# A change to a kernel

A Trainium2 kernel in raw Bass. Each change is traced through the code before it is run; then its result is given, and at the end why.

## The inputs

From the reference program:

~~~python
kernel_name = 'mk_decoder_preln_d1_seqx_r4_866df9'
~~~

The reference program's inputs, by name, type and shape:

~~~text
x: float32 [16, 256, 256]
ctx_1024: float32 [16, 256, 256]
L0_attn_ln1_w: float32 [256]
L0_attn_Wq: float32 [256, 256]
L0_attn_Wk: float32 [256, 256]
L0_attn_Wv: float32 [256, 256]
L0_attn_rel_bias: float32 [32, 16]
L0_attn_scale: float32 [16]
L0_attn_Wo: float32 [256, 256]
L0_attn_ln2_w: float32 [256]
L0_attn_W1: float32 [256, 1024]
L0_attn_W2: float32 [1024, 256]
L0_xattn_Wq: float32 [256, 256]
L0_xattn_Wk: float32 [256, 256]
L0_xattn_Wv: float32 [256, 256]
L0_xattn_Wo: float32 [256, 256]
L0_xattn_lambda_param: float32 []
L0_xattn_ln1_g: float32 [256]
L0_xattn_ln1_b: float32 [256]
L0_xattn_ln2_g: float32 [256]
L0_xattn_ln2_b: float32 [256]
L0_xattn_ffn_w1: float32 [256, 1024]
L0_xattn_ffn_b1: float32 [1024]
L0_xattn_ffn_w2: float32 [1024, 256]
L0_xattn_ffn_b2: float32 [256]
L0_ffn_scale: float32 [256]
L0_ffn_centroids: float32 [8, 256]
L0_ffn_up_w: float32 [8, 256, 1024]
L0_ffn_down_w: float32 [8, 512, 256]
~~~

## The kernel

This version passes the check below. Parts that the changes do not touch are left out, as marked.

~~~python
from contextlib import ExitStack
import numpy as np
import concourse.bass as bass
import concourse.mybir as mybir
F32 = mybir.dt.float32
F32R = mybir.dt.float32r
F16 = mybir.dt.float16
BF16 = mybir.dt.bfloat16
I32 = mybir.dt.int32
U32 = mybir.dt.uint32
ALU = mybir.AluOpType
ACT = mybir.ActivationFunctionType
AX_X = mybir.AxisListType.X
P = 128
B, S, D = 16, 256, 256
T = S // P
C = D // P
H0, D0 = 16, 16
H1, D1 = 8, 32
HID = 1024
J = HID // P
E = 8
EH = 512
EJ = EH // P
BUCKETS = 32
NT = B * T
TILES_MAX = NT + E - 1
SHARED = 23040
QUARTERS = 4
ROUTE_IN_TILE = 25
ROUTE_EXPERTS = ROUTE_IN_TILE + QUARTERS + 3
ROUTE_ALL = ROUTE_EXPERTS + 6
RN_STEPS = 15
SCOLS = S + P + 1
GROUP = 4
TOP_BANKS = (3, 7)
COPIES = P // H0
NPA, NPB = 8, 6
def a_s(*heads):
    return ("score", "A", heads)
def b_s(*heads):
    return ("score", "B", heads)
PLAN = [a_s(0, 1), a_s(2, 3), ("lengths", "C", 0), ("out", "D", 0), ("out", "D", 1), ("rows", "C", 0)]
# ... lines 44 to 49 left out
    def add(banks, jobs):
        out.extend((job, banks[n % len(banks)]) for n, job in enumerate(jobs))
# ... lines 52 to 75 left out
UNSIGNALLED = ("A.o0", "A.o1", "B.o0", "B.o1")
BANKS, BANK_OF = {}, {}
# ... lines 78 to 80 left out
SPLIT = ("w11", "w01", "w02",)
SPLIT_FROM = 3
PHASES = [(0, 1, "P"), (1, 1, "PA"), (2, 1, "PAB"), (3, 1, "PABD"), (4, B - 4, "PABDC"), (B, 1, "ABDC"),
          (B + 1, 1, "BDC"), (B + 2, 1, "DC"), (B + 3, 1, "C")]
class Turn:
    def __init__(self, phase, k):
        self.first, self.count, self.stages = PHASES[phase]
        self.phase, self.k = phase, k
    def batch(self, stage):
        return self.k + (self.first - "PABDC".index(stage))
    def _before(self, job, counted):
        bank = [j for j in BANKS[BANK_OF[job]] if counted(j)]
        before = sum(n * sum(j[0] in st for j in bank) for _, n, st in PHASES[:self.phase])
        mine = [j for j in bank if j[0] in self.stages]
        return self.k * len(mine) + (before + mine.index(job))
    def used(self, job):
        return self._before(job, lambda j: True)
    def signalled(self, job):
        return self._before(job, lambda j: j not in UNSIGNALLED)
def build(nc, d):
    ctx = ExitStack()
    with ctx:
        _build(nc, d, ctx)
def _build(nc, d, ctx):
    def sem(name):
        return ctx.enter_context(nc.semaphore(name))
    def sbuf(stack, name, shape, dt=F32):
        return stack.enter_context(nc.sbuf_tensor(name, shape, dt))
    LONE = (mybir.EngineType.Pool, mybir.EngineType.SP)
    s_passed = {e: sem(f"waits_passed_{n}") for n, e in enumerate(LONE + (mybir.EngineType.DVE,))}
    def wait(eng, s, value, lone=False):
        if isinstance(value, int):
            if value > 0:
                eng.wait_ge(s, value)
            return
        eng.wait_ge(s, value)
        if lone or eng.engine in LONE:
            eng.sem_inc(s_passed[eng.engine], 1)
    toep = nc.dram_tensor("toep", (H0, P, 3 * P), F32, kind="Internal")
    rows_x = nc.dram_tensor("rows_x", (B * S, D), F32, kind="Internal")
    rows_skip = nc.dram_tensor("rows_skip", (B * S, D), F32, kind="Internal")
    hi_of = {name: nc.dram_tensor(f"rounded_{name}", (P, C * HID), F32, kind="Internal") for name in SPLIT}
    low_of = {name: nc.dram_tensor(f"low_{name}", (P, C * HID), F32, kind="Internal") for name in SPLIT}
    bank = [ctx.enter_context(nc.psum_tensor(f"bank{n}", [P, 512], F32)) for n in range(8)]
    bank_full = [sem(f"bank_full{n}") for n in range(8)]
    bank_free = [sem(f"bank_free{n}") for n in range(8)]
    def claim(pe, turn, job):
        wait(pe, bank_free[BANK_OF[job]], turn.used(job))
        return bank[BANK_OF[job]]
    def full(eng, turn, job):
        wait(eng, bank_full[BANK_OF[job]], turn.signalled(job) + 1)
        return bank[BANK_OF[job]]
    def taken(eng, turn, job, lone=False):
        wait(eng, bank_free[BANK_OF[job]], turn.used(job) + 1, lone)
    def f_sem(job):
        return bank_full[BANK_OF[job]]
    def e_sem(job):
        return bank_free[BANK_OF[job]]
    ident = sbuf(ctx, "ident", [P, P])
# ... lines 140 to 167 left out
        at = [first]
        def carve(name, shape, dt=F32):
            n = int(np.prod(shape[1:]))
            place[name] = at[0]
            words = n if dt not in (F16, BF16) else n // 2
            start = at[0]
            at[0] += -(-words // 8) * 8
            assert at[0] <= SHARED, f"{name} finds no room"
            view = shared[0:shape[0], start:start + words]
            if dt != F32:
                view = view.bitcast(dt)
            dims = "abcd"[:len(shape) - 1]
            return view.rearrange(f"p ({' '.join(dims)}) -> p {' '.join(dims)}", **dict(zip(dims, shape[1:])))
# ... lines 181 to 234 left out
    def doubles(stack, sizes, wanted):
        made, at = {}, 0
        for name, words in sizes:
            if name not in wanted:
                sbuf(stack, f"under_{name}", [P, words])
                continue
            alias, shape = wanted[name]
            made[alias] = sbuf(stack, alias, shape, F32R)
            if words > C * HID and name != "made0":
                sbuf(stack, f"above_{name}", [P, words - int(np.prod(shape[1:]))])
        return made
# ... lines 246 to 258 left out
    def in_a(name, shape, dt=F32):
        words = int(np.prod(shape[1:])) // (2 if dt == F16 else 1)
        in_pa.append((name, words))
        return sbuf(pa, name, shape, dt)
# ... lines 263 to 293 left out
    def flat(ap):
        return ap.rearrange("p a b -> p (a b)")
# ... lines 296 to 305 left out
    PER_BATCH = {
# ... lines 307 to 316 left out
    def after(eng, name, batch, n=None, lone=False):
        per = PER_BATCH[name]
        wait(eng, sig[name], batch * per + (per if n is None else n), lone)
# ... lines 320 to 322 left out
    def bc(ap, n):
        return ap.unsqueeze(len(ap.shape)).to_broadcast(list(ap.shape) + [n])
    def over_t(ap):
        return ap.unsqueeze(1).to_broadcast([P, T, D])
    def tok(t):
        return slice(t * P, (t + 1) * P)
    block = ctx.enter_context(nc.Block())
    ctx.enter_context(nc.allow_non_contiguous_dma(reason="a few vectors laid over partitions, once"))
    def w_view(ap):
        return ap.rearrange("(c p) n -> p c n", p=P)
    def on_all(ap):
        return ap.rearrange("(o n) -> o n", o=1).to_broadcast([P, ap.shape[0]])
    bias_loads = [(onehot, d["bucket_onehot"]), (relb[:], d["L0_attn_rel_bias"])]
# ... lines 336 to 359 left out
    BIAS_LOADED, ALL_LOADED, QK_LOADED, V_LOADED, A_LOADED, LATER_LOADED = (
        16 * len(loads) for loads in (bias_loads, setup_loads, qk_loads, v_loads, a_loads, later_loads))
    CONSTS = 9
# ... lines 363 to 365 left out
    def of_batch(tiles, b):
        one = tiles[b:b + 1] if isinstance(b, int) else tiles[bass.ds(b, 1)]
        return one.rearrange("o p t n -> (o p) t n")
    def each(eng, body, skip=0):
        for phase, (_, count, _) in list(enumerate(PHASES))[skip:]:
            if count == 1:
                body(Turn(phase, 0))
            else:
                with eng.Fori(0, count) as k:
                    body(Turn(phase, k))
# ... lines 376 to 394 left out
    down = sbuf(ctx, "down", [P, E, EJ, D])
    m_xhi = sbuf(ctx, "m_xhi", [P, 2, C, P], F32R)
    m_xlow = sbuf(ctx, "m_xlow", [P, 2, C, P], F32R)
    UP_HI_END = E * C * 2 * EH - 5 * C * S
# ... lines 399 to 401 left out
    m_row = moe("m_row", [P, 2, 2, 1], U32)
    m_token = moe("m_token", [P, 2, 1], U32)
    m_in = moe("m_in", [P, 2, D])
    m_skip = moe("m_skip", [P, 2, D])
    m_sg = moe("m_sg", [P, 2, EH])
    m_h = moe("m_h", [P, 2, EH])
    m_hT = moe("m_hT", [P, 2, EJ, P])
    m_out = moe("m_out", [P, 2, D])
# ... lines 410 to 434 left out
    BY_TILE = {"m_loaded": 16, "m_skip": 16, "m_row": 1, "m_x": 1, "m_xT": 1, "m_xl": 1, "m_up": 1, "m_silu": 1,
               "m_h": 1, "m_ht": 1, "m_hT": 1, "m_down": 1, "m_out": 1, "m_stored": 16}
    mig = [{name: sem(f"{name}{u}") for name in BY_TILE} for u in range(2)]
    def after_tile(eng, name, k, u, n=1):
        wait(eng, mig[u][name], (k + n) * BY_TILE[name])
    def phase1_over(eng):
        after(eng, "c_expert", B - 1)
        after(eng, "c_rows", B - 1)
        after(eng, "c_stored", B - 1)
    PAIRS = (TILES_MAX - 1) // 2
    H_BANK, DOWN_BANK = (6, 2), (7, 4)
    def tile_steps(eng, body):
        body(0, 2, 2, 2)
        with eng.Fori(0, PAIRS - 3) as k:
            body(k + 1, 2, 2, 2)
        body(PAIRS - 2, 2, 2, TILES_MAX - 2 * PAIRS)
        body(PAIRS - 1, 2, TILES_MAX - 2 * PAIRS, 0)
        if TILES_MAX > 2 * PAIRS:
            body(PAIRS, 1, 0, 0)
    @block.sync
    def _(sp):
        for dst, src in bias_loads:
            sp.dma_start(dst, src).then_inc(s_bias, 16)
        sp.dma_start(x_in[:], of_batch(x_tiles, 0)).then_inc(sig["a_loaded"], 16)
        for dst, src in setup_loads:
            sp.dma_start(dst, src).then_inc(s_setup_dma, 16)
        for dst, src in qk_loads:
            sp.dma_start(dst, src).then_inc(s_qk, 16)
# ... lines 463 to 475 left out
        def load_experts():
            after(sp, "b_xl", B - 1)
            for e in range(E):
                sp.dma_start(up[:, e], w_view(d["L0_ffn_up_w"][e])).then_inc(s_up[e], 16)
                sp.dma_start(down[:, e], w_view(d["L0_ffn_down_w"][e])).then_inc(s_wmoe, 16)
        def turn(it):
            if it.first == B + 1:
                load_experts()
            if it.first == SPLIT_FROM:
# ... lines 485 to 487 left out
                for name in SPLIT:
                    sp.dma_start(flat(weight_hi[name][:]).bitcast(F32), hi_of[name].ap()).then_inc(s_round[name], 16)
            if "P" in it.stages and it.first > 0:
                b = it.batch("P")
# ... lines 492 to 498 left out
            if it.first == SPLIT_FROM - 1:
                for n, name in enumerate(SPLIT):
                    sp.wait_ge(s_hi, n + 1)
                    sp.dma_start(hi_of[name].ap(), made_low[n % 2].bitcast(F32)).then_inc(s_hi_out[name], 16)
                    sp.wait_ge(s_low, n + 1)
                    sp.dma_start(low_of[name].ap(), made_low[n % 2].bitcast(F32)).then_inc(s_low_out[name], 16)
            if "A" in it.stages and it.first >= SPLIT_FROM:
                full(sp, it, f"A.s{H0 - 1}")
                sp.dma_start(flat(w01_low[:]).bitcast(F32), low_of["w01"].ap()).then_inc(s_low_in["w01"], 16)
                after(sp, "a_p_used", it.batch("A"))
                sp.dma_start(flat(w02_low[:]).bitcast(F32), low_of["w02"].ap()).then_inc(s_low_in["w02"], 16)
            if "B" in it.stages:
                after(sp, "b_p_used", it.batch("B"))
                if it.first == SPLIT_FROM - 1:
                    sp.wait_ge(s_low_out["w11"], 16)
                sp.dma_start(flat(w11_low[:]).bitcast(F32), low_of["w11"].ap()).then_inc(s_low_in["w11"], 16)
            if "C" in it.stages:
                b = it.batch("C")
# ... lines 517 to 521 left out
    def _(act):
        copy = nc.scalar.copy
# ... lines 524 to 527 left out
        def copy_tops(rounds):
            for n in rounds:
                act.wait_ge(s_top_full, n + 1)
                pair = bias_max[n // 4][:, 2 * (n % 4):2 * (n % 4) + 2]
                copy(pair, bank[TOP_BANKS[n % 2]][:].rearrange("p (h s) -> p h s", s=S)).then_inc(s_top, 1)
        copy_tops(range(4))
        def bias_exp():
            for q in range(H0 // GROUP):
                act.wait_ge(s_eb, 2 * q + 2)
                part = eb[:, GROUP * q:GROUP * q + GROUP, 0:S + P]
                nc.scalar.activation(part, part, ACT.Exp).then_inc(s_exp, 1)
        def round_aside(which):
            for n in which:
                if n == 0:
                    act.wait_ge(s_w, 4 * C + 3)
                if n == 2:
                    act.wait_ge(s_low_out[SPLIT[0]], 16)
                copy(made_low[n % 2], flat(weight[SPLIT[n]][:])).then_inc(s_hi, 1)
        def round_up_weights(which):
            for e in which:
                act.wait_ge(s_up[e], 16)
                copy(flat(up_hi[:, e]), flat(up[:, e])).then_inc(s_up_hi, 1)
        def evacuate(it, job, dst, view=None):
            src = full(act, it, job)[:]
            copy(dst, src if view is None else view(src)).then_inc(e_sem(job), 1)
        def turn(it):
            A, Bb, Dd, Cc = (st in it.stages for st in "ABDC")
            a, b, dd, c = (it.batch(st) for st in "ABDC")
            def scaled_rows():
                after(act, "c_norms", c)
                for t in range(T):
                    after(act, "c_xs", c, t + 1)
                    nc.scalar.activation(c_rows[:, t, 0:D], c_rows[:, t, 0:D], ACT.Copy, scale=c_sc[:, 6, t:t + 1]
                                         ).then_inc(sig["c_rows"], 1)
# ... lines 562 to 565 left out
            if Dd:
                copy(flat(d_qT_hi[:]), full(act, it, "D.q")[:]).then_inc(sig["d_qhi"], 1)
            if it.first == B + 2:
                after(act, "x1_kept", B - 1)
# ... lines 570 to 577 left out
            def high(job, dst):
                ps = full(act, it, job)
                copy(dst[:].rearrange("p c s -> p (c s)"), ps[:]).then_inc(sig["b_hi"], 1)
# ... lines 581 to 583 left out
            def hidden(n):
                ps = full(act, it, f"D.h{n}")
                nc.scalar.activation(b_hT[:, 2 * n], ps[:, 0:S], ACT.Relu, bias=b11[:, 2 * n:2 * n + 1])
                nc.scalar.activation(b_hT[:, 2 * n + 1], ps[:, S:], ACT.Relu,
                                     bias=b11[:, 2 * n + 1:2 * n + 2]).then_inc(e_sem(f"D.h{n}"), 1)
# ... lines 589 to 611 left out
            if A:
                if not isinstance(a, int) or a > 0:
                    after(act, "b_mv", a - 1)
                copy(x_keep[:], x_in[:]).then_inc(sig["a_kept"], 1)
                if it.first == 1:
                    bias_exp()
# ... lines 618 to 655 left out
            if Bb:
                if Dd:
                    after(act, "x1_kept2", dd)
                copy(x1_keep[:], x1[:]).then_inc(sig["x1_kept"], 1)
            if Cc:
                for t in range(T):
# ... lines 662 to 670 left out
            if A and it.first >= SPLIT_FROM:
                copy(flat(a_zT_hi[:]), full(act, it, "A.z")[:]).then_inc(sig["a_zhi"], 1)
            elif A:
                evacuate(it, "A.z", a_xnT[:].rearrange("p c s -> p (c s)"))
            if A:
# ... lines 676 to 679 left out
                for n in range(4):
                    ps = full(act, it, f"A.h{n}")
                    dst = flat(a_hT[:, 2 * n:2 * n + 2])
                    if it.first >= SPLIT_FROM:
                        nc.scalar.activation(flat(a_hT_hi[:, 2 * n:2 * n + 2]), ps[:], ACT.Relu).then_inc(sig["a_hhi"], 1)
                    else:
                        nc.scalar.activation(dst, ps[:], ACT.Relu).then_inc(e_sem(f"A.h{n}"), 1)
# ... lines 687 to 692 left out
                for t in range(T):
                    nc.scalar.activation(a_xl[:, t], x_in[:, t], ACT.Identity, scale=a_sc[:, 1, t:t + 1],
                                         bias=a_sc[:, 7, t:t + 1]).then_inc(sig["a_xl"], 1)
        each(act, turn)
        act.wait_ge(s_iota, 8)
        act.wait_ge(s_route, ROUTE_IN_TILE)
        nc.scalar.activation(number[:, :, 1], in_tile[:], ACT.Copy, scale=io_p[:, 0:1]).then_inc(s_numbered, 1)
        def transposed(k, u):
            after_tile(act, "m_x", k, u)
            copy(flat(m_xhi[:, u]), bank[u][:, 0:C * P]).then_inc(mig[u]["m_xT"], 1)
        def step(k, n, nxt, nxt2):
            for u in range(n):
                after_tile(act, "m_up", k, u)
                nc.scalar.activation(m_sg[:, u], bank[3 + 2 * u][:], ACT.Silu).then_inc(mig[u]["m_silu"], 1)
                after_tile(act, "m_ht", k, u)
                copy(m_hT[:, u].rearrange("p j s -> p (j s)"), bank[H_BANK[u]][:]).then_inc(mig[u]["m_hT"], 1)
            for u in range(nxt):
                transposed(k + 1, u)
        transposed(0, 0)
        transposed(0, 1)
        tile_steps(act, step)
    @block.gpsimd
    def _(pool):
        done = [0]
        def const(ins):
            ins.then_inc(s_const, 1)
            done[0] += 1
# ... lines 720 to 744 left out
        def power(out, in_, name):
            pool.tensor_tensor(out, in_, mhalf[:, 0:out.shape[-1]], ALU.pow).then_inc(sig[name], 1)
# ... lines 747 to 771 left out
        def layer(mv, rs, name, batch, eps):
            pool.tensor_scalar(rs[:, 0], mv[:, :, 1], eps, None, ALU.add).then_inc(sig[name], 1)
            after(pool, name, batch, 1)
            power(rs[:, 1], rs[:, 0], name)
# ... lines 776 to 826 left out
        for io, pattern, base, by_partition in (
                (io_e, [[1, E]], 0, 0), (io_t, [[P, NT]], 0, 0), (io_i, [[1, TILES_MAX]], 0, 0), (io_n, [[1, NT]], 0, 0),
                (io_r, [[1, P]], 0, 0), (io_p, [[1, 1]], 1, 1)):
            pool.iota(io[:], pattern=pattern, base=base, channel_multiplier=by_partition,
                      allow_small_or_imprecise_dtypes=True).then_inc(s_iota, 1)
        pool.memset(ones_nt[:], 1.0).then_inc(s_iota, 1)
        pool.affine_select(out=tri[:], in_=ones[:], compare_op=ALU.is_gt, fill=0.0, base=0, pattern=[[1, P]],
# ... lines 834 to 836 left out
        pool.tensor_tensor(number[:, :, 0], in_tile[:], io_n[:].unsqueeze(2).to_broadcast([P, NT, TILES_MAX]),
                           ALU.mult).then_inc(s_numbered, 1)
        def gather(dst, src, rows, name, u):
            pool.indirect_dma_start(out=dst[:, u], out_offset=None, in_=src.ap(),
                                    in_offset=bass.IndirectOffsetOnAxis(ap=rows, axis=0)
                                    ).then_inc(mig[u][name], 16)
        pool.wait_ge(s_route, ROUTE_ALL)
        for u in range(2):
            gather(m_in, rows_x, sorted_row[:, u:u + 1], "m_loaded", u)
        for u in range(2):
            gather(m_skip, rows_skip, sorted_row[:, u:u + 1], "m_skip", u)
        for u in range(2):
            after_tile(pool, "m_x", 0, u)
            gather(m_in, rows_x, sorted_row[:, 2 + u:3 + u], "m_loaded", u)
        def step(k, n, nxt, nxt2):
            for u in range(nxt2):
                after_tile(pool, "m_x", k + 1, u)
                after_tile(pool, "m_row", k, u)
                gather(m_in, rows_x, m_row[:, 0, u], "m_loaded", u)
            for u in range(n):
                after_tile(pool, "m_out", k, u)
                pool.indirect_dma_start(
                    out=d["out"], out_offset=bass.IndirectOffsetOnAxis(ap=m_token[:, u], axis=0),
                    in_=m_out[:, u], in_offset=None, bounds_check=B * S - 1, oob_is_err=False,
                ).then_inc(mig[u]["m_stored"], 16)
                if u < nxt:
                    gather(m_skip, rows_skip, m_row[:, 1, u], "m_skip", u)
        tile_steps(pool, step)
        for u in range(2):
            pool.wait_ge(mig[u]["m_stored"], 16 * ((TILES_MAX + 1 - u) // 2))
    @block.vector
    def _(dve):
        tt, ts = dve.tensor_tensor, dve.tensor_scalar
        def scale_rows(w, n, loaded, value):
            dve.wait_ge(loaded, value)
            for c in range(C):
                ts(w[:, c], w[:, c], ln0[:, n, c:c + 1], None, ALU.mult).then_inc(s_w, 1)
        def scale_b_weights():
            dve.wait_ge(s_later, LATER_LOADED)
            ts(w1q[:], w1q[:], float(D1) ** -0.5, None, ALU.mult).then_inc(s_w, 1)
            dve.wait_ge(s_lam, 4)
            ts(w1o[:], w1o[:], lam[:, 0:1], None, ALU.mult).then_inc(s_w, 1)
        def fold_gain():
            dve.wait_ge(s_fold, 1)
            tt(b11[:], bank[0][:, 0:J], b11[:], ALU.add).then_inc(s_w, 1)
            for c in range(C):
                ts(w11[:, c], w11[:, c], gain1[:, 0, c:c + 1], None, ALU.mult).then_inc(s_w, 1)
        def subtract_maxima():
            for q in range(H0 // GROUP):
                if q % 2 == 0:
                    dve.wait_ge((s_tp, s_tp2)[q // 2], 16 * T)
                dve.wait_ge(s_top, 2 * q + 2)
                heads = slice(GROUP * q, GROUP * q + GROUP)
                top = bias_max[q // 2][:, GROUP * (q % 2):GROUP * (q % 2) + GROUP]
                tt(eb[:, heads, S:S + P], eb[:, heads, P:S], top[:, :, 0:P], ALU.subtract).then_inc(s_eb, 1)
                dve.wait_ge(s_eb, 2 * q + 1)
                tt(eb[:, heads, 0:S], eb[:, heads, 0:S], top, ALU.subtract).then_inc(s_eb, 1)
        def low_parts(which):
            for n in which:
                dve.wait_ge(s_hi, n + 1)
                dve.wait_ge(s_hi_out[SPLIT[n]], 16)
                tt(made_low[n % 2], flat(weight[SPLIT[n]][:]), made_low[n % 2].bitcast(F32), ALU.subtract).then_inc(s_low, 1)
        def rest_of_up(halves):
            for n in halves:
                e, c_ = n // C, n % C
                if c_ == 0:
                    dve.wait_ge(s_up_hi, e + 1)
                ins = tt(up_low[:, e, c_], up[:, e, c_], up_hi[:, e, c_].bitcast(F32), ALU.subtract)
            ins.then_inc(s_up_low, len(halves) // C)
        def rest(it, job, dst, hi, name, n=None):
            ps = full(dve, it, job)
            first = SPLIT_FROM - 1 if name[0] == "a" else 0
            wait(dve, sig[name], (it.batch("D" if name == "d_qhi" else "A") - first) * PER_BATCH[name] + (n or 1))
            if n:
                ins = dve.scalar_tensor_tensor(flat(dst), ps[:], 0.0, flat(hi).bitcast(F32), ALU.max, ALU.subtract)
            else:
                ins = tt(flat(dst), ps[:], flat(hi).bitcast(F32), ALU.subtract)
            ins.then_inc(e_sem(job), 1)
        def rest_of_hidden(it, which):
            for n in which:
                part = slice(2 * n, 2 * n + 2)
                rest(it, f"A.h{n}", a_hT_low[:, part], a_hT_hi[:, part], "a_hhi", n + 1)
        def stats(x, st, mv, s_stats, s_mv, batch):
            for t in range(T):
                dve.bn_stats(st[:, t], x[:, t]).then_inc(sig[s_stats], 1)
            for t in range(T):
                after(dve, s_stats, batch, t + 1, lone=True)
                dve.bn_aggr(mv[:, t], st[:, t]).then_inc(sig[s_mv], 1)
        def shifted(out, x, mv, scale, name):
            for t in range(T):
                ts(out[:, t], x[:, t], mv[:, t, 0:1], scale[:, t:t + 1], ALU.subtract,
                   ALU.mult).then_inc(sig[name], 1)
# ... lines 929 to 954 left out
        def turn(it):
            A, Bb, Dd, Cc = (st in it.stages for st in "ABDC")
            a, b, dd, c = (it.batch(st) for st in "ABDC")
            def nearest():
                after(dve, "c_nx", c)
                for t in range(T):
                    ts(c_tmp[:, t], cnorm[:], c_nx[:, t:t + 1], None, ALU.add).then_inc(sig["c_tmp"], 1)
                after(dve, "c_tmp", c)
                ps = full(dve, it, "C.dist")
                tt(c_nd[:], ps[:, 0:T * E].rearrange("p (t e) -> p t e", e=E), c_tmp[:],
                   ALU.subtract).then_inc(e_sem("C.dist"), 1)
                taken(dve, it, "C.dist", lone=True)
                for t in range(T):
# ... lines 968 to 974 left out
            def low(job, n, lo, hi):
                after(dve, "b_hi", b, n)
                tt(lo[:].rearrange("p c s -> p (c s)"), bank[BANK_OF[job]][:],
                   hi[:].bitcast(F32).rearrange("p c s -> p (c s)"), ALU.subtract).then_inc(e_sem(job), 1)
            def inverse_lengths(a, between):
                x, xh, y, u, w = (a_nw[:, n] for n in range(5))
                step = [0]
                def link(ins, ready=True):
                    ins.then_inc(sig["a_rn"], 1)
                    step[0] += 1
                    if ready:
                        after(dve, "a_rn", a, step[0])
# ... lines 987 to 1009 left out
            def low_k():
                if Bb:
                    low("B.k", 1, b_kl, b_kh)
# ... lines 1013 to 1016 left out
            def heads(t):
                ps = bank[BANK_OF[f"A.qk{t}"]]
                tt(a_hat[:, t].rearrange("p (h d) -> p h d", d=D0), ps[:].rearrange("p (h d) -> p h d", d=D0),
                   bc(a_rn[:, t], D0), ALU.mult).then_inc(e_sem(f"A.qk{t}"), 1)
# ... lines 1021 to 1027 left out
            def maxima(jobs):
                for n in jobs if Bb else ():
                    ps = full(dve, it, f"B.m{n}")
                    dve.tensor_reduce(b_nm[:, n // 4, :, n % 4, 0:1], ps[:].rearrange("p (m s) -> p m s", s=S), AX_X,
                                      ALU.max, negate=True).then_inc(e_sem(f"B.m{n}"), 1)
# ... lines 1033 to 1160 left out
        dve.wait_ge(s_lam, 1)
        ts(lam[:, 1:2], lam[:, 1:2], 1.0, None, ALU.add).then_inc(s_lam, 1)
        dve.wait_ge(s_lam, 2)
        dve.reciprocal(lam[:, 2:3], lam[:, 1:2]).then_inc(s_lam, 1)
        dve.wait_ge(s_lam, 3)
        ts(lam[:, 0:1], lam[:, 2:3], -1.0, 1.0, ALU.mult, ALU.add).then_inc(s_lam, 1)
        dve.wait_ge(s_pe_setup, 2)
        ts(cent_t[:].rearrange("p c e -> p (c e)"), bank[1][:, 0:C * E], 2.0, None, ALU.mult).then_inc(s_cent, 1)
        dve.wait_ge(s_cent, 1)
        tt(cent_sq[:], cent_t[:], cent_t[:], ALU.mult).then_inc(s_cent, 1)
        dve.wait_ge(s_pe_setup, 3)
        ts(cnorm[:], bank[2][:, 0:E], 0.25, None, ALU.mult).then_inc(s_cent, 1)
        dve.wait_ge(s_cent, 3)
        dve.wait_ge(s_sc, 2)
        dve.wait_ge(s_qk, QK_LOADED)
        for c in range(C):
            ts(w0qk[:, c], w0qk[:, c], ln0[:, 0, c:c + 1], None, ALU.mult).then_inc(s_w, 1)
        scale_rows(w0v, 0, s_v, V_LOADED)
        dve.wait_ge(s_const, CONSTS)
# ... lines 1180 to 1184 left out
        def chain(ins):
            ins.then_inc(s_route, 1)
            link[0] += 1
            dve.wait_ge(s_route, link[0])
        def over(ap, n, m):
            return ap.unsqueeze(1).to_broadcast([P, n, m])
        chain(tt(oh[:], bc(expert_of[:], E), over(io_e[:], NT, E), ALU.is_equal))
# ... lines 1192 to 1225 left out
        chain(ts(r_id[:, 1], found[:, 0], float(P), -1.0, ALU.mult, ALU.add))
        chain(tt(r_id[:, 2], r_id[:, 0], found[:, 1], ALU.add))
        chain(tt(r_id[:, 2], r_id[:, 2], r_id[:, 1], ALU.add))
        chain(ts(r_id[:, 3], r_id[:, 2], float(B * S - 1), None, ALU.min))
        chain(dve.tensor_copy(sorted_row[:], r_id[:, 3]))
        assert link[0] == ROUTE_ALL
        rest_of_up(range(12, 16))
        def rest_of_rows(k, u):
            after_tile(dve, "m_xT", k, u)
            tt(flat(m_xlow[:, u]), bank[u][:, 0:C * P], flat(m_xhi[:, u]).bitcast(F32), ALU.subtract
               ).then_inc(mig[u]["m_xl"], 1)
        for u in range(2):
            rest_of_rows(0, u)
        def of_tile(which, i):
            return r_id[:, which, i:i + 1] if isinstance(i, int) else r_id[:, which, bass.ds(i, 1)]
        def step(k, n, nxt, nxt2):
            for u in range(n):
                after_tile(dve, "m_silu", k, u)
                tt(m_h[:, u], bank[2 + 2 * u][:], m_sg[:, u], ALU.mult).then_inc(mig[u]["m_h"], 1)
            for u in range(nxt2):
                after_tile(dve, "m_loaded", k + 1, u)
                ts(m_row[:, 0, u], of_tile(3, 2 * k + 4 + u), 1.0, None, ALU.mult).then_inc(mig[u]["m_row"], 1)
            for u in range(n):
                after_tile(dve, "m_stored", k, u, 0)
                ts(m_token[:, u], of_tile(2, 2 * k + u), 1.0, None, ALU.mult)
                after_tile(dve, "m_down", k, u)
                after_tile(dve, "m_skip", k, u)
                if u < nxt:
                    ts(m_row[:, 1, u], of_tile(3, 2 * k + 2 + u), 1.0, None, ALU.mult)
                tt(m_out[:, u], bank[DOWN_BANK[u]][:, 0:D], m_skip[:, u], ALU.add).then_inc(mig[u]["m_out"], 1)
                if u == 0:
                    for v in range(nxt):
                        rest_of_rows(k + 1, v)
        tile_steps(dve, step)
    @block.tensor
    def _(pe):
        mm = nc.tensor.matmul
        def product(out, lhsT, rhs, first=True, last=True, **kw):
            return mm(out, lhsT=lhsT, rhs=rhs, start=first, stop=last, **kw)
        pe.wait_ge(s_relb, 1)
        product(bank[0][:, 0:S], relb_rows.rearrange("b h g -> b (h g)"), onehot).then_inc(s_pe_setup, 1)
        pe.wait_ge(s_setup_dma, ALL_LOADED)
        pe.wait_ge(s_const, CONSTS)
# ... lines 1269 to 1275 left out
        def spread_tops(rounds):
            for n in rounds:
                if n >= 2:
                    pe.wait_ge(s_top, n - 1)
                for h in (2 * n, 2 * n + 1):
                    row = ident[:, COPIES * h:COPIES * h + 1].to_broadcast([P, P])
                    ins = product(bank[TOP_BANKS[n % 2]][:, h % 2 * S:h % 2 * S + S], row, top_rows)
                ins.then_inc(s_top_full, 1)
# ... lines 1284 to 1287 left out
        def transposes(it, job, x):
            ps = claim(pe, it, job)
            for c in range(C):
                for t in range(T):
                    ins = nc.tensor.transpose(ps[:, c * S + t * P:c * S + (t + 1) * P], x[:, t, c * P:(c + 1) * P],
                                              ident[:])
            ins.then_inc(f_sem(job), 1)
        def rows_out(it, job, xT, w, of_tile=tok):
            ps = claim(pe, it, job)
            for t in range(T):
                for c in range(C):
                    ins = product(ps[:, t * D:(t + 1) * D], xT[:, c, of_tile(t)], w[:, c, :], c == 0, c == C - 1)
            ins.then_inc(f_sem(job), 1)
        def cols_out(it, job, xT, w, first_chunk):
            ps = claim(pe, it, job)
            for m in range(2):
                for c in range(C):
                    at = (first_chunk + m) * P
                    ins = product(ps[:, m * S:(m + 1) * S], w[:, c, at:at + P], xT[:, c, :], c == 0, c == C - 1)
            ins.then_inc(f_sem(job), 1)
# ... lines 1308 to 1321 left out
        def scores_a(it, heads):
            rows = {n: slice(64 * (n % 2), 64 * (n % 2) + 64) for n in heads}
            ps = {n: claim(pe, it, f"A.s{n}") for n in heads}
            for n in heads:
                product(ps[n][:, 0:S], a_kT[rows[n], n // 2, 0:P], a_qT[rows[n], n // 2, :])
            for n in heads:
                product(ps[n][:, S:SCOLS], a_kT[rows[n], n // 2, P:], a_qT[rows[n], n // 2, 0:SCOLS - S]
                        ).then_inc(f_sem(f"A.s{n}"), 1)
# ... lines 1330 to 1412 left out
            def rough(jobs):
                ps = {n: claim(pe, it, f"B.m{n}") for n in jobs}
                for m in range(C):
                    for n in jobs:
                        r = 32 * (n % 4)
                        ins = product(ps[n][:, m * S:(m + 1) * S], b_qh[r:r + 32, m, tok(n // 4)],
                                      b_kh[r:r + 32, m, :])
                        if m == C - 1:
                            ins.then_inc(f_sem(f"B.m{n}"), 1)
# ... lines 1422 to 1459 left out
            def out_eighth(n):
                if n == 0:
                    claim(pe, it, "D.out")
                t, ps = n // 4, bank[BANK_OF["D.out"]]
                for j in range(2 * (n % 4), 2 * (n % 4) + 2):
                    if t == 0 and j % 2 == 0:
                        taken(pe, it, f"D.h{j // 2}")
                    ins = product(ps[:, t * D:(t + 1) * D], b_hT[:, j, tok(t)], w12[:, j, :], j == 0, j == J - 1)
                if n == 7:
                    ins.then_inc(f_sem("D.out"), 1)
# ... lines 1470 to 1553 left out
        flat = oh[:].rearrange("p n e -> p (n e)")
        product(bank[0][:, 0:NT * E], tri[:], flat)
        product(bank[1][:, 0:NT * E], ones[:], flat).then_inc(s_pp, 1)
        pe.wait_ge(s_numbered, 2)
        for n in range(NT):
            if n % (NT // QUARTERS) == 0:
                pe.wait_ge(s_route, ROUTE_IN_TILE + 1 + n // (NT // QUARTERS))
            ins = product(bank[2][:, 0:2 * TILES_MAX], in_row[:, n], number[:, n].rearrange("p w i -> p (w i)"),
                          n == 0, n == NT - 1)
        ins.then_inc(s_pp, 1)
        pe.wait_ge(s_route, ROUTE_ALL)
        pe.wait_ge(s_wmoe, 16 * E)
        pe.wait_ge(s_up_low, E)
        def transpose_in(k, u):
            after_tile(pe, "m_loaded", k, u)
            after_tile(pe, "m_xl", k, u, 0)
            for c in range(C):
                ins = nc.tensor.transpose(bank[u][:, c * P:(c + 1) * P], m_in[:, u, c * P:(c + 1) * P], ident[:])
            ins.then_inc(mig[u]["m_x"], 1)
        transpose_in(0, 0)
        transpose_in(0, 1)
        def step(k, n, nxt, nxt2):
            expert = []
            for u in range(n):
                i = 2 * k + u
                at = tile_expert[0:1, i:i + 1] if isinstance(i, int) else tile_expert[0:1, bass.ds(i, 1)]
                expert.append(pe.value_load(at, min_val=0, max_val=E - 1))
            def up_half(u, half, x_low_new):
                for x, w_part in ((m_xhi, up_hi), (m_xhi, up_low), (m_xlow, up_hi)):
                    if x is m_xlow and x_low_new:
                        after_tile(pe, "m_xl", k, u)
                    for c in range(C):
                        w = w_part[:, bass.ds(expert[u], 1), c, half * EH:(half + 1) * EH]
                        ins = product(bank[2 + 2 * u + half][:], x[:, u, c], w.rearrange("p o n -> p (o n)"),
                                      c == 0 and x is m_xhi and w_part is up_hi, c == C - 1 and x is m_xlow)
                return ins
            def turn_hidden(u):
                after_tile(pe, "m_h", k, u)
                if u == 0:
                    after_tile(pe, "m_hT", k, 0, 0)
                for j in range(EJ):
                    ins = nc.tensor.transpose(bank[H_BANK[u]][:, j * P:(j + 1) * P], m_h[:, u, j * P:(j + 1) * P],
                                              ident[:])
                ins.then_inc(mig[u]["m_ht"], 1)
            def down_tile(u):
                after_tile(pe, "m_hT", k, u)
                if u == 0:
                    after_tile(pe, "m_out", k, 0, 0)
                for j in range(EJ):
                    w = down[:, bass.ds(expert[u], 1), j, :]
                    ins = product(bank[DOWN_BANK[u]][:, 0:D], m_hT[:, u, j], w.rearrange("p o n -> p (o n)"), j == 0,
                                  j == EJ - 1)
                ins.then_inc(mig[u]["m_down"], 1)
            after_tile(pe, "m_xT", k, 0)
            after_tile(pe, "m_h", k, 0, 0)
            after_tile(pe, "m_hT", k, 1, 0)
            up_half(0, 0, True)
            up_half(0, 1, False).then_inc(mig[0]["m_up"], 1)
            if n == 2:
                after_tile(pe, "m_xT", k, 1)
                after_tile(pe, "m_h", k, 1, 0)
                after_tile(pe, "m_out", k, 1, 0)
                up_half(1, 1, True)
            turn_hidden(0)
            if n == 2:
                up_half(1, 0, False).then_inc(mig[1]["m_up"], 1)
            down_tile(0)
            if n == 2:
                turn_hidden(1)
            for u in range(nxt):
                transpose_in(k + 1, u)
            if n == 2:
                down_tile(1)
        tile_steps(pe, step)
_INS = ["x", "ctx_1024", "L0_attn_ln1_w", "L0_attn_Wq", "L0_attn_Wk", "L0_attn_Wv", "L0_attn_rel_bias",
        "L0_attn_scale", "L0_attn_Wo", "L0_attn_ln2_w", "L0_attn_W1", "L0_attn_W2", "L0_xattn_Wq", "L0_xattn_Wk",
        "L0_xattn_Wv", "L0_xattn_Wo", "L0_xattn_lambda_param", "L0_xattn_ln1_g", "L0_xattn_ln1_b",
        "L0_xattn_ln2_g", "L0_xattn_ln2_b", "L0_xattn_ffn_w1", "L0_xattn_ffn_b1", "L0_xattn_ffn_w2",
        "L0_xattn_ffn_b2", "L0_ffn_scale", "L0_ffn_centroids", "L0_ffn_up_w", "L0_ffn_down_w"]
def bucket_onehot():
    dist = np.arange(S)
    exact = BUCKETS // 2
    safe = np.maximum(dist, 1).astype(np.float32)
    ratio = np.log(safe / np.float32(exact)) / np.float32(np.log(128 / exact)) * np.float32(BUCKETS - exact)
    bucket = np.where(dist < exact, dist, np.minimum(exact + ratio.astype(np.int32), BUCKETS - 1))
    return (np.arange(BUCKETS)[:, None] == bucket[None, :]).astype(np.float32)
def kernel(**inputs):
# ... lines 1641 to 1644 left out
    for name in _INS:
# ... lines 1646 to 1649 left out
        d[name] = nc.dram_tensor(f"in_{name}", a.shape, mybir.dt.from_np(a.dtype), kind="ExternalInput").ap()
    a = bucket_onehot()
    arrays["in_bucket_onehot"] = a
    d["bucket_onehot"] = nc.dram_tensor("in_bucket_onehot", a.shape, F32, kind="ExternalInput").ap()
    d["out"] = nc.dram_tensor("out_rows", (B * S, D), F32, kind="ExternalOutput").ap()
# ... lines 1655 to 1658 left out
~~~

## The check

Each version is built for the chip and then run in the instruction-level simulator with its race detector on. The run must end, and the outputs must be finite and agree with the reference within bounds. A version can fail by a data race, a semaphore race, a deadlock, NaN or inf, wrong values, a read of memory that it has not written, or a refusal by the build. The simulator fills memory that was never written with NaN and refuses most reads of bytes that still belong to an earlier tile. The race detector takes semaphore waits and drains, with what follows from them, as order. Queue order serves between TensorE's matmuls and transposes, except in the row-tile case below; on another engine it does not order a compute instruction's write after an earlier compute instruction's read, whatever the distance. It also counts as data races, when nothing orders them, two engines on one PSUM bank and 32-partition quadrant, reads included; two matmuls from different row tiles of one tiling mode into one bank and quadrant; and two Pool instructions in which different Q7 cores both read or both write the same 16 partitions, the cores being counted from each operand's start partition. A wait on an engine's compute instruction covers its earlier compute instructions. Most reads of SBUF or PSUM bytes last written under another tensor's name are refused, padding included.

## Change 1, to the kernel above

~~~diff
--- before.py
+++ after.py
@@ -441,16 +441,21 @@
         after(eng, "c_expert", B - 1)
         after(eng, "c_rows", B - 1)
         after(eng, "c_stored", B - 1)
-    PAIRS = (TILES_MAX - 1) // 2
-    H_BANK, DOWN_BANK = (6, 2), (7, 4)
+    PAIRS = TILES_MAX // 2
+    H_BANK = (6, 1)
+    assert TILES_MAX == 2 * PAIRS + 1
+    def x_bank(u):
+        return bank[0][:, u * C * P:(u + 1) * C * P]
+    def down_bank(u):
+        return bank[7][:, u * D:(u + 1) * D]
     def tile_steps(eng, body):
         body(0, 2, 2, 2)
-        with eng.Fori(0, PAIRS - 3) as k:
-            body(k + 1, 2, 2, 2)
-        body(PAIRS - 2, 2, 2, TILES_MAX - 2 * PAIRS)
-        body(PAIRS - 1, 2, TILES_MAX - 2 * PAIRS, 0)
-        if TILES_MAX > 2 * PAIRS:
-            body(PAIRS, 1, 0, 0)
+        body(1, 2, 2, 2)
+        with eng.Fori(0, PAIRS - 4) as k:
+            body(k + 2, 2, 2, 2)
+        body(PAIRS - 2, 2, 2, 1)
+        body(PAIRS - 1, 2, 1, 0)
+        body(PAIRS, 1, 0, 0)
     @block.sync
     def _(sp):
         for dst, src in bias_loads:
@@ -699,15 +704,16 @@
         nc.scalar.activation(number[:, :, 1], in_tile[:], ACT.Copy, scale=io_p[:, 0:1]).then_inc(s_numbered, 1)
         def transposed(k, u):
             after_tile(act, "m_x", k, u)
-            copy(flat(m_xhi[:, u]), bank[u][:, 0:C * P]).then_inc(mig[u]["m_xT"], 1)
+            copy(flat(m_xhi[:, u]), x_bank(u)).then_inc(mig[u]["m_xT"], 1)
         def step(k, n, nxt, nxt2):
-            for u in range(n):
-                after_tile(act, "m_up", k, u)
-                nc.scalar.activation(m_sg[:, u], bank[3 + 2 * u][:], ACT.Silu).then_inc(mig[u]["m_silu"], 1)
-                after_tile(act, "m_ht", k, u)
-                copy(m_hT[:, u].rearrange("p j s -> p (j s)"), bank[H_BANK[u]][:]).then_inc(mig[u]["m_hT"], 1)
-            for u in range(nxt):
-                transposed(k + 1, u)
+            for u in range(2):
+                if u < n:
+                    after_tile(act, "m_up", k, u)
+                    nc.scalar.activation(m_sg[:, u], bank[3 + 2 * u][:], ACT.Silu).then_inc(mig[u]["m_silu"], 1)
+                    after_tile(act, "m_ht", k, u)
+                    copy(m_hT[:, u].rearrange("p j s -> p (j s)"), bank[H_BANK[u]][:]).then_inc(mig[u]["m_hT"], 1)
+                if u < nxt:
+                    transposed(k + 1, u)
         transposed(0, 0)
         transposed(0, 1)
         tile_steps(act, step)
@@ -848,19 +854,26 @@
         for u in range(2):
             after_tile(pool, "m_x", 0, u)
             gather(m_in, rows_x, sorted_row[:, 2 + u:3 + u], "m_loaded", u)
+        def store(k, u, n, more):
+            after_tile(pool, "m_out", k, u, n)
+            pool.indirect_dma_start(
+                out=d["out"], out_offset=bass.IndirectOffsetOnAxis(ap=m_token[:, u], axis=0),
+                in_=m_out[:, u], in_offset=None, bounds_check=B * S - 1, oob_is_err=False,
+            ).then_inc(mig[u]["m_stored"], 16)
+            if more:
+                gather(m_skip, rows_skip, m_row[:, 1, u], "m_skip", u)
+        def next_rows(k, u):
+            after_tile(pool, "m_x", k + 1, u)
+            after_tile(pool, "m_row", k, u)
+            gather(m_in, rows_x, m_row[:, 0, u], "m_loaded", u)
         def step(k, n, nxt, nxt2):
-            for u in range(nxt2):
-                after_tile(pool, "m_x", k + 1, u)
-                after_tile(pool, "m_row", k, u)
-                gather(m_in, rows_x, m_row[:, 0, u], "m_loaded", u)
-            for u in range(n):
-                after_tile(pool, "m_out", k, u)
-                pool.indirect_dma_start(
-                    out=d["out"], out_offset=bass.IndirectOffsetOnAxis(ap=m_token[:, u], axis=0),
-                    in_=m_out[:, u], in_offset=None, bounds_check=B * S - 1, oob_is_err=False,
-                ).then_inc(mig[u]["m_stored"], 16)
-                if u < nxt:
-                    gather(m_skip, rows_skip, m_row[:, 1, u], "m_skip", u)
+            if not isinstance(k, int) or k > 0:
+                store(k, 1, 0, n == 2)
+            if nxt2 > 0:
+                next_rows(k, 0)
+            store(k, 0, 1, nxt > 0)
+            if nxt2 > 1:
+                next_rows(k, 1)
         tile_steps(pool, step)
         for u in range(2):
             pool.wait_ge(mig[u]["m_stored"], 16 * ((TILES_MAX + 1 - u) // 2))
@@ -1232,30 +1245,41 @@
         rest_of_up(range(12, 16))
         def rest_of_rows(k, u):
             after_tile(dve, "m_xT", k, u)
-            tt(flat(m_xlow[:, u]), bank[u][:, 0:C * P], flat(m_xhi[:, u]).bitcast(F32), ALU.subtract
+            tt(flat(m_xlow[:, u]), x_bank(u), flat(m_xhi[:, u]).bitcast(F32), ALU.subtract
                ).then_inc(mig[u]["m_xl"], 1)
         for u in range(2):
             rest_of_rows(0, u)
         def of_tile(which, i):
             return r_id[:, which, i:i + 1] if isinstance(i, int) else r_id[:, which, bass.ds(i, 1)]
+        def next_row(k, u):
+            after_tile(dve, "m_loaded", k + 1, u)
+            ts(m_row[:, 0, u], of_tile(3, 2 * k + 4 + u), 1.0, None, ALU.mult).then_inc(mig[u]["m_row"], 1)
+        def hidden_tile(k, u):
+            after_tile(dve, "m_silu", k, u)
+            tt(m_h[:, u], bank[2 + 2 * u][:], m_sg[:, u], ALU.mult).then_inc(mig[u]["m_h"], 1)
+        def sum_out(k, u, back, more):
+            after_tile(dve, "m_stored", k, u, -back)
+            ts(m_token[:, u], of_tile(2, 2 * k + u - 2 * back), 1.0, None, ALU.mult)
+            after_tile(dve, "m_down", k, u, 1 - back)
+            after_tile(dve, "m_skip", k, u, 1 - back)
+            if more:
+                ts(m_row[:, 1, u], of_tile(3, 2 * k + 2 + u - 2 * back), 1.0, None, ALU.mult)
+            tt(m_out[:, u], down_bank(u), m_skip[:, u], ALU.add).then_inc(mig[u]["m_out"], 1)
         def step(k, n, nxt, nxt2):
-            for u in range(n):
-                after_tile(dve, "m_silu", k, u)
-                tt(m_h[:, u], bank[2 + 2 * u][:], m_sg[:, u], ALU.mult).then_inc(mig[u]["m_h"], 1)
-            for u in range(nxt2):
-                after_tile(dve, "m_loaded", k + 1, u)
-                ts(m_row[:, 0, u], of_tile(3, 2 * k + 4 + u), 1.0, None, ALU.mult).then_inc(mig[u]["m_row"], 1)
-            for u in range(n):
-                after_tile(dve, "m_stored", k, u, 0)
-                ts(m_token[:, u], of_tile(2, 2 * k + u), 1.0, None, ALU.mult)
-                after_tile(dve, "m_down", k, u)
-                after_tile(dve, "m_skip", k, u)
-                if u < nxt:
-                    ts(m_row[:, 1, u], of_tile(3, 2 * k + 2 + u), 1.0, None, ALU.mult)
-                tt(m_out[:, u], bank[DOWN_BANK[u]][:, 0:D], m_skip[:, u], ALU.add).then_inc(mig[u]["m_out"], 1)
-                if u == 0:
-                    for v in range(nxt):
-                        rest_of_rows(k + 1, v)
+            hidden_tile(k, 0)
+            if nxt2 > 0:
+                next_row(k, 0)
+            if not isinstance(k, int) or k > 0:
+                sum_out(k, 1, 1, n == 2)
+            if nxt > 0:
+                rest_of_rows(k + 1, 0)
+            if n == 2:
+                hidden_tile(k, 1)
+            if nxt2 > 1:
+                next_row(k, 1)
+            sum_out(k, 0, 0, nxt > 0)
+            if nxt > 1:
+                rest_of_rows(k + 1, 1)
         tile_steps(dve, step)
     @block.tensor
     def _(pe):
@@ -1568,16 +1592,15 @@
             after_tile(pe, "m_loaded", k, u)
             after_tile(pe, "m_xl", k, u, 0)
             for c in range(C):
-                ins = nc.tensor.transpose(bank[u][:, c * P:(c + 1) * P], m_in[:, u, c * P:(c + 1) * P], ident[:])
+                ins = nc.tensor.transpose(x_bank(u)[:, c * P:(c + 1) * P], m_in[:, u, c * P:(c + 1) * P], ident[:])
             ins.then_inc(mig[u]["m_x"], 1)
         transpose_in(0, 0)
         transpose_in(0, 1)
         def step(k, n, nxt, nxt2):
-            expert = []
-            for u in range(n):
-                i = 2 * k + u
+            expert = {}
+            def choose(u, i):
                 at = tile_expert[0:1, i:i + 1] if isinstance(i, int) else tile_expert[0:1, bass.ds(i, 1)]
-                expert.append(pe.value_load(at, min_val=0, max_val=E - 1))
+                expert[u] = pe.value_load(at, min_val=0, max_val=E - 1)
             def up_half(u, half, x_low_new):
                 for x, w_part in ((m_xhi, up_hi), (m_xhi, up_low), (m_xlow, up_hi)):
                     if x is m_xlow and x_low_new:
@@ -1587,43 +1610,44 @@
                         ins = product(bank[2 + 2 * u + half][:], x[:, u, c], w.rearrange("p o n -> p (o n)"),
                                       c == 0 and x is m_xhi and w_part is up_hi, c == C - 1 and x is m_xlow)
                 return ins
+            def up_tile(u):
+                after_tile(pe, "m_xT", k, u)
+                after_tile(pe, "m_h", k, u, 0)
+                up_half(u, 1, True)
+                up_half(u, 0, False).then_inc(mig[u]["m_up"], 1)
             def turn_hidden(u):
                 after_tile(pe, "m_h", k, u)
-                if u == 0:
-                    after_tile(pe, "m_hT", k, 0, 0)
+                after_tile(pe, "m_hT", k, u, 0)
                 for j in range(EJ):
                     ins = nc.tensor.transpose(bank[H_BANK[u]][:, j * P:(j + 1) * P], m_h[:, u, j * P:(j + 1) * P],
                                               ident[:])
                 ins.then_inc(mig[u]["m_ht"], 1)
-            def down_tile(u):
-                after_tile(pe, "m_hT", k, u)
-                if u == 0:
-                    after_tile(pe, "m_out", k, 0, 0)
+            def down_tile(u, back):
+                after_tile(pe, "m_hT", k, u, 1 - back)
+                after_tile(pe, "m_out", k, u, -back)
                 for j in range(EJ):
-                    w = down[:, bass.ds(expert[u], 1), j, :]
-                    ins = product(bank[DOWN_BANK[u]][:, 0:D], m_hT[:, u, j], w.rearrange("p o n -> p (o n)"), j == 0,
-                                  j == EJ - 1)
+                    w = down[:, bass.ds(expert[u - 2 * back], 1), j, :]
+                    ins = product(down_bank(u), m_hT[:, u, j], w.rearrange("p o n -> p (o n)"), j == 0, j == EJ - 1)
                 ins.then_inc(mig[u]["m_down"], 1)
-            after_tile(pe, "m_xT", k, 0)
-            after_tile(pe, "m_h", k, 0, 0)
-            after_tile(pe, "m_hT", k, 1, 0)
-            up_half(0, 0, True)
-            up_half(0, 1, False).then_inc(mig[0]["m_up"], 1)
+            further = not isinstance(k, int) or k > 0
+            choose(0, 2 * k)
+            if further:
+                choose(-1, 2 * k - 1)
+            up_tile(0)
+            if further:
+                down_tile(1, 1)
             if n == 2:
-                after_tile(pe, "m_xT", k, 1)
-                after_tile(pe, "m_h", k, 1, 0)
-                after_tile(pe, "m_out", k, 1, 0)
-                up_half(1, 1, True)
+                choose(1, 2 * k + 1)
             turn_hidden(0)
+            if nxt > 0:
+                transpose_in(k + 1, 0)
             if n == 2:
-                up_half(1, 0, False).then_inc(mig[1]["m_up"], 1)
-            down_tile(0)
+                up_tile(1)
+            down_tile(0, 0)
             if n == 2:
                 turn_hidden(1)
-            for u in range(nxt):
-                transpose_in(k + 1, u)
-            if n == 2:
-                down_tile(1)
+            if nxt > 1:
+                transpose_in(k + 1, 1)
         tile_steps(pe, step)
 _INS = ["x", "ctx_1024", "L0_attn_ln1_w", "L0_attn_Wq", "L0_attn_Wk", "L0_attn_Wv", "L0_attn_rel_bias",
         "L0_attn_scale", "L0_attn_Wo", "L0_attn_ln2_w", "L0_attn_W1", "L0_attn_W2", "L0_xattn_Wq", "L0_xattn_Wk",
~~~

### Trace

1. The hunks in order:
 - Helpers: `PAIRS = TILES_MAX // 2`; `H_BANK` becomes (6, 1); `x_bank(u)` is half u of bank 0; `down_bank(u)` is half u of bank 7; `tile_steps` peels body 1.
 - ACT: `transposed` reads `x_bank(u)` and is interleaved per u.
 - Pool: `store` and `next_rows` are split out, with tile 1's store moved one step later.
 - DVE: `rest_of_rows` reads `x_bank(u)`; `sum_out(k, 1, 1, ...)` moves one step later and reads `down_bank(u)`.
 - PE: transposes go into `x_bank(u)`; `up_tile` is new; `down_tile(1, 1)` moves one step later; `expert` becomes a dictionary.

2. Loop shape. `NT` = 32 and `TILES_MAX` = 32 + 8 - 1 = 39. `PAIRS` is 19 by either formula, and 2 * 19 + 1 = 39 satisfies the assert. Bodies are 0, 1, then k + 2 for k in 0..14 (2..16), then 17 with (2, 2, 1), 18 with (2, 1, 0) and 19 with (1, 0, 0). Every pair is visited once, so the trip count agrees.

3. Sizes. `C * P` = 256 fp32, so `x_bank(0)` is columns 0..255 of bank 0 and `x_bank(1)` is columns 256..511. These are 1 KiB each, in one 2 KiB bank over all 128 partitions. `D` = 256, so both down tiles likewise share bank 7. The operands are in bounds and legal for their engines.

4. Can PE write one half of bank 0 while ACT reads the other? Before the steps PE runs `transpose_in(0, 0)` and `transpose_in(0, 1)`.
 - The first ends with an increment of `mig[0]["m_x"]` to 1.
 - The second waits for `m_loaded` at 16 on u = 1. Its `after_tile(pe, "m_xl", k, u, 0)` asks for (0 + 0) * 1 = 0, so `wait` issues nothing.
 - ACT's `transposed(0, 0)` waits only for `mig[0]["m_x"]` >= 1, then reads `x_bank(0)`.

 The m_loaded wait cannot order ACT's read before the second transposes. Pool issues both first gathers right after `ROUTE_ALL`, with no wait on ACT. ACT's wait also covers only the first pair of transposes, not the following pair. The write into columns 256..511 and the read of columns 0..255 are therefore unordered, on the same bank and all four quadrants. The Trainium skill's PSUM page states that a different address in the same bank and quadrant still collides, and that the hardware does not arbitrate. Before the change these were banks 0 and 1, so there was no such pair. This is a finding.

5. The same bank has a second pair at the start. DVE's `rest_of_rows(0, 0)` waits for `mig[0]["m_xT"]` >= 1 and reads `x_bank(0)`. ACT's `transposed(0, 1)` waits for `mig[1]["m_x"]` >= 1 and reads `x_bank(1)`. Neither waits for the other. Two reads by ACT and DVE of one bank and quadrant also count, by the check's own wording.

6. Does bank 7 have an order? At step 1 PE runs `up_tile(0)`, then `down_tile(1, 1)`, which writes columns 256..511 for tile 1 of pair 0. DVE's `sum_out(0, 0, 0, True)`, at the end of step 0, reads columns 0..255. Waits of `down_tile(1, 1)` with k = 1:
 - `m_hT` on u = 1 at (1 + 0) = 1.
 - `m_out` on u = 1 at (1 - 1) = 0, so nothing.

 The `m_hT` wait leads back through `m_ht` to `m_h` on u = 1, signalled by `hidden_tile(0, 1)`, which DVE issues before `sum_out(0, 0, ...)`. `up_tile(0)` waits for `m_xT`, for `m_h` on u = 0 at 1 and for `m_xl` on u = 0 at 2. That last is raised by `rest_of_rows(1, 0)`, also before the sum. No path makes PE follow the read, so bank 7 has a further unordered pair.

7. Banks 2 to 6 and 1. `up_tile(u)` waits for `m_h` at k, so DVE has read bank 2 + 2u. That DVE read followed `m_silu`, so ACT has finished bank 3 + 2u. `turn_hidden(u)` waits for `m_hT` at k before rewriting bank 6 or 1. Routing's use of bank 1 ends before `ROUTE_ALL`, as its product is signalled by `s_pp`; the DVE lines that read it are left out, and nothing rests on them. These banks hold.

8. Could a hang come first? Step 0:
 - PE `up_tile(0)` feeds ACT's Silu, then `hidden_tile(0, 0)`, then `turn_hidden(0)`, then ACT's copy into `m_hT`.
 - `transpose_in(1, 0)` needs `m_loaded` 32, which Pool's gather after the first `m_x` provides, and `m_xl` 1.
 - `next_row(0, 0)` needs the same 32.
 - `rest_of_rows(1, 0)` follows ACT's `transposed(1, 0)`.
 - `up_tile(1)` comes before `hidden_tile(0, 1)` needs it, and `down_tile(0, 0)` before `sum_out(0, 0, ...)`.

 At step 1, Pool's `store(1, 1, 0, True)` needs `m_out` 1 on u = 1. `sum_out(1, 1, 1, True)` supplies it after `down_tile(1, 1)`. No cycle shows.

9. The tail. At step 19 `down_tile(1, 1)`, `sum_out(19, 1, 1, False)` and `store(19, 1, 0, False)` finish tile 37, and `down_tile(0, 0)` finishes tile 38. The stores total 20 on u = 0 and 19 on u = 1. The final waits are 16 * 20 and 16 * 19, which match.

10. Shared rows. `sum_out` writes `m_token` only after the earlier `m_stored` count, and rewrites `m_row[:, 1, u]` only after `m_skip` shows the gather that used it has ended. The index `2 * k + u - 2 * back` gives 2k - 1 for u = 1, matching `choose(-1, 2 * k - 1)`. The values themselves look right.

11. Weighing. The pair in step 4 is met first, before the first tile step, and no semaphore orders it on any schedule. Steps 5 and 6 add more of the same kind. Counts, bounds and the tail give no earlier build failure or hang. The forecast is a data race through PSUM bank 0, between PE's `transpose_in(0, 1)` and ACT's `transposed(0, 0)`.

Verdict before the run: it fails with a data race (chance of passing: 4 in 100).

### Result

The version failed with a data race.

~~~text
PsumBankConflict: PSUM bank conflict (core 0): Activation READ(bank0) and the earlier PE WRITE(bank0) both use PSUM bank 0, partitions 0-31, and nothing orders them: the earlier instruction is PE instruction #6795 and engine Activation is only synchronized with PE instructions through #6793.
Prior Instruction I-6518 :  PE Matmult out=[dt.float32@bank0_set+384:[[512, 128], [1, 128]]] in=[dt.float32@ident_set:[[128, 128], [1, 128]], dt.float32@shared_set+14384:[[23040, 128], [1, 128]]] start_tensor_calc=True stop_tensor_calc=True is_transpose=True tile_size=(128, 128) tile_position=(0, 0)  update:S[m_x1]++1
Current Instruction I-1199 : ACT TensorCopy wait:S[m_x0]>=1 out=[dt.float32r@m_xhi_set:[[512, 128], [1, 256]]] in=[dt.float32@bank0_set:[[512, 128], [1, 256]]]  update:S[m_xT0]++1
~~~

## Trying a fix

Step 4 found this: PE #6795 is the second transpose of `transpose_in(0, 1)` (bank0+384, `m_x1`), while I-1199, ordered only through #6793 by `m_x0`, is `transposed(0, 0)`. Cross-tile waits in PE also mend steps 5 and 6 while keeping the shared banks.

~~~diff
--- before.py
+++ after.py
@@ -1591,5 +1591,5 @@
         def transpose_in(k, u):
             after_tile(pe, "m_loaded", k, u)
-            after_tile(pe, "m_xl", k, u, 0)
+            after_tile(pe, "m_xl", k, 1 - u, u)
             for c in range(C):
                 ins = nc.tensor.transpose(x_bank(u)[:, c * P:(c + 1) * P], m_in[:, u, c * P:(c + 1) * P], ident[:])
@@ -1625,5 +1625,5 @@
             def down_tile(u, back):
                 after_tile(pe, "m_hT", k, u, 1 - back)
-                after_tile(pe, "m_out", k, u, -back)
+                after_tile(pe, "m_out", k, 1 - u, 0)
                 for j in range(EJ):
                     w = down[:, bass.ds(expert[u - 2 * back], 1), j, :]
~~~

Each transpose pair now follows DVE's read of the other half, hence ACT's too. Each down tile likewise follows the other half's sum; DVE order makes the replaced waits redundant. The awaited counts arise earlier in the pipeline: `rest_of_rows` and `sum_out` need only PE work issued before the new waits, so no cycle is seen. The main risk is another fault, hidden so far, in the register-indexed steps or the delayed stores. Chance of passing: 88 in 100.

The patched version passed the check.

The run confirms that both cross-tile waits together pass the simulator; it was not run on a chip. The patch cures the fault by real order and keeps the packed banks and the delayed down tile. It gives up overlap between PE's writes to one half and the reads of the other, which a shared bank forbids anyway. The `m_out` hunk was not tested alone, so its need rests on step 6.

## Why change 1 failed

The check's rule and the Trainium skill's PSUM page both go by bank and 32-partition quadrant, so disjoint columns do not help. Before the change the two transposed tiles had banks 0 and 1, and the two down tiles banks 7 and 4, so waits on each tile's own semaphores were enough.

A chip would be harmed where the accesses overlap: the same page says a TensorE write against a ScalarE read raises `PSUM_COLLISION` and gives the reader mostly wrong data. Not run on a chip.

The trace in hindsight. The forecast was right. Step 4 decided it: it named the pair that the message prints, and the zero `m_xl` wait.

Step 5's ACT and DVE reads of bank 0 are ordered in the patched version by the same `m_xl` line, since `m_x1` now follows `mig[0]["m_xl"]`. Step 6's bank 7 pair was not the one reported. The patched version closes it with `after_tile(pe, "m_out", k, 1 - u, 0)`: `down_tile(1, 1)` at k = 1 then waits for `mig[0]["m_out"]` >= 1, which `sum_out(0, 0, ...)` raises.

Step 7's sentence on routing's use of bank 1 speaks of DVE lines that are left out, but the order does not need them: `turn_hidden(1)` waits for `m_h` on u = 1, and that wait covers every earlier DVE instruction. The patched version keeps the step order and tail, and its run ended and passed, which settles steps 8 and 9 for the simulator.

To carry over. When a change packs two tiles that had separate PSUM banks into halves of one bank, check that any two accesses by different engines to one 32-partition quadrant of that bank are ordered one way or the other, whichever half each touches and even when both are reads, since waits on one half's own semaphores need not cover the accesses to the other half.
